# A change to a kernel

A Trainium2 kernel in raw Bass. Each change is traced through the code before it is run; then its result is given, and at the end why.

## The inputs

From the reference program:

~~~python
kernel_name = 'mk_gnn_resnorm_d2_gnn_r8_3acd85'
~~~

The reference program's inputs, by name, type and shape:

~~~text
x: float32 [12500, 32]
src: int32 [400000]
dst: int32 [400000]
edge_attr_32: float32 [400000, 32]
L0_gnn_W1: float32 [32, 32]
L0_gnn_att_s1: float32 [2, 16]
L0_gnn_att_d1: float32 [2, 16]
L0_gnn_b1: float32 [32]
L0_gnn_ea1: float32 [1]
L0_gnn_W2: float32 [32, 32]
L0_gnn_att_s2: float32 [2, 16]
L0_gnn_att_d2: float32 [2, 16]
L0_gnn_b2: float32 [32]
L0_gnn_W3: float32 [32, 32]
L0_gnn_att_s3: float32 [1, 32]
L0_gnn_att_d3: float32 [1, 32]
L0_gnn_b3: float32 [32]
L1_gnn_W1: float32 [96, 64]
L1_gnn_b1: float32 [64]
L1_gnn_W2: float32 [64, 32]
L1_gnn_b2: float32 [32]
~~~

## The kernel

This version passes the check below. Parts that the changes do not touch are left out, as marked.

~~~python
import concourse.bass as bass
from concourse import mybir
from contextlib import ExitStack
N_NODES, N_EDGES, F = 12500, 400000, 32
HID = 64
P = 128
NT = 98
NP = P * NT
NQ = 4
L = 512
SQ = 32
W = L // SQ
NB = 4
NI = 196 // NB
NC = 196
Q = NC * L
EP = NQ * Q
EL = EP + NP
ROW = F + 2
OW = F + 4
BIG = float(2 ** 126)
TU = 7
NU = NT // TU
# ... lines 24 to 27 left out
HALF = NC // 2
ROUND = float(3 * 2 ** 22)
def need(eng, sem, value):
    if isinstance(value, int) and value <= 0:
        return
    eng.wait_ge(sem, value)
def build(nc, I, out):
# ... lines 35 to 37 left out
    with ctx:
        ctx.enter_context(nc.allow_non_contiguous_dma(reason="small parameter and index loads"))
        def dram(name, shape, dt):
            return nc.dram_tensor(name, shape, dt, kind="Internal").ap()
        def sb(name, shape, dt=fp32):
            return ctx.enter_context(nc.sbuf_tensor(name, shape, dt))
        def sem(name):
            return ctx.enter_context(nc.semaphore(name))
        def view(t, offset, dims, parts=P, p0=0):
            row = 1
            for n in t.shape[1:]:
                row *= n
            return bass.AP(tensor=t, offset=offset + p0 * row, ap=[[row, parts]] + dims)
        dstp = I["dst"]
        rrow = dram("rrow", (EP, 1), bf16)
        startd = dram("startd", (NP + P,), fp32)
# ... lines 54 to 60 stand in the diff
        ones = sb("ones", [P, P])
        qsel = sb("qsel", [P, P], bf16)
        nid = sb("nid", [P, NT])
        x_nm = sb("x_nm", [P, NT, F])
        x1_nm = sb("x1_nm", [P, NT, F])
        idx_all = sb("idx_all", [P, NC + NB, W], i32)
        start_nm = sb("start_nm", [P, NT])
        end_nm = sb("end_nm", [P, NT])
        has_nm = sb("has_nm", [P, NT])
        hasb_nm = sb("hasb_nm", [P, NT])
        cross_nm = sb("cross_nm", [P, NT, 3])
        last_nm = sb("last_nm", [P, NT], i32)
        scat_nm = sb("scat_nm", [P, NT], i32)
        tmp_a = sb("tmp_a", [P, NT])
# ... lines 75 to 84 stand in the diff
        att_col = [sb(f"att_col{l}", [P, 1]) for l in range(3)]
        w_as = [sb(f"w_as{l}", [P, P]) for l in range(3)]
        same_head = [sb(f"same_head{h}", [P, P]) for h in (1, 2)]
        ad_sel = sb("ad_sel", [NQ, 2, P])
        w_node = [sb(f"w_node{l}", [P, 4, ROW]) for l in range(3)]
# ... lines 90 to 98 stand in the diff
        d0f = sb("d0f", [112, TU])
        rowbuf = sb("rowbuf", [P, 2, TU, L], i32)
        rowidx = sb("rowidx", [P, 2, TU], i32)
        nid_half = sb("nid_half", [P, NT])
        sign_sum = sb("sign_sum", [P, NT])
# ... lines 104 to 110 stand in the diff
        r_sb = [sb(f"r_sb{b}", [P, L]) for b in range(2)]
        adf = [sb(f"adf{b}", [P, L]) for b in range(2)]
        u_sb = sb("u_sb", [P, L])
        pc = sb("pc", [P, L])
        mb = [sb(f"mb{b}", [P, L + 1]) for b in range(2)]
        s_b = [sb(f"s_b{b}", [P, L]) for b in range(2)]
# ... lines 117 to 124 stand in the diff
        sidx = [sb(f"sidx{b}", [P, TU], i32) for b in range(2)]
        ng = [sb(f"ng{b}", [P, TU, OW]) for b in range(2)]
# ... lines 127 to 138 left out
        std = sb("std", [P, TU])
        xn = [sb(f"xn{b}", [P, TU, F]) for b in range(2)]
# ... lines 141 to 151 stand in the diff
            "cnta", "cntb", "pdiag", "pbc", "ready", "wpe", "ticks2", "tickl")}
        E = {n: sem("e_" + n) for n in (
            "ld0", "ld1", "pr", "rs", "pad", "tin", "adf", "pas", "u", "lm", "mbc", "mb", "mn", "dif", "exp",
# ... lines 155 to 161 stand in the diff
        def tick(eng, which):
            eng.sem_inc(S[which], 1)
        block = ctx.enter_context(nc.Block())
        def chunk_rows(rows, v):
            t = rows.rearrange("(v p j) w -> v p (j w)", p=P, j=W)
            return t[v, :, :] if isinstance(v, int) else t[bass.ds(v, 1), :, :].rearrange("v p k -> (v p) k")
        def chunk_tile(t, k):
            row = 1
            for n in t.shape[1:]:
                row *= n
            return bass.AP(tensor=t, offset=0, ap=[[row, P], [1, k]])
        def quarters(rows, v):
# ... lines 174 to 181 stand in the diff
            n_par = [0]
            def par(o, i):
                eng.dma_start(o, i).then_inc(S["par"], 16)
                n_par[0] += 1
            eng.dma_start(d0i[:, :], bass.AP(tensor=dstp.tensor, offset=LEAD, ap=[[TU * L, 112], [L, TU]])).then_inc(S["d0"], 16)
            for k in range(8):
                at = k * HALF * L
                eng.dma_start(dt_[:, k, :], bass.AP(tensor=dstp.tensor, offset=LEAD + at - 1, ap=[[L, HALF], [1, L + 1]]))\
                   .then_inc(S["tiles"], 16)
            eng.dma_start(headidx[:, :], bass.AP(tensor=dstp.tensor, offset=LEAD, ap=[[Q, NQ], [1, 1]])).then_inc(S["hd"], 16)
            eng.wait_ge(S["const"], 4)
            for l in range(3):
                par(w_in[l][:, :], I[f"L0_gnn_W{l + 1}"])
                par(bias[l][:, :], I[f"L0_gnn_b{l + 1}"].partition_broadcast(P))
                att_s, att_d = I[f"L0_gnn_att_s{l + 1}"], I[f"L0_gnn_att_d{l + 1}"]
                heads, ch = att_d.shape
                for q in range(NQ):
                    par(att_col[l][q * F:(q + 1) * F, :], att_s.rearrange("a (c b) -> (a c) b", b=1))
                for h in range(2):
                    o = w_att[l][h * ch:(h + 1) * ch, F + h:F + h + 1] if heads == 2 else w_att[l][:, F + h:F + h + 1]
# ... lines 202 to 218 stand in the diff
            eng.wait_ge(S["startw"], 32)
            eng.dma_start(end_nm[:, :], startd[1:NP + 1].rearrange("(p t) -> p t", t=NT)).then_inc(S["endr"], 16)
            eng.wait_ge(S["rw"], 1)
            for k in range(8):
                at = (k % 2) * HALF * NQ * L + (k // 2) * L
                eng.dma_start(bass.AP(tensor=rrow.tensor, offset=at, ap=[[NQ * L, HALF], [1, L]]), rbf[:, k, :]).then_inc(S["rw"], 16)
            def load_r(v, b, s):
                eng.dma_start(r_in[b][:, :], quarters(rrow, v)).then_inc(s, 16)
            def load_gat(layer, v, b):
# ... lines 228 to 230 left out
                eng.dma_start(ad[b][:, :, :].rearrange("q e h -> q (e h)"), quarters(aux[0:EP, :], v)).then_inc(E[f"ld{b}"], 16)
                load_r(v, b, E[f"ld{b}"])
            wide_v = auxx.rearrange("(p e) c -> p (e c)", p=P)
            def node(step):
                n0 = step * NU
                if step:
                    if step < 4:
                        src = bass.AP(tensor=state.tensor, offset=(EP - NQ * L + L - 1) * OW, ap=[[0, P], [L * OW, 3], [1, OW]])
                        for b in range(2):
                            eng.wait_ge(E[f"st{b}"], done_st(step - 1))
                        eng.dma_start(ends[:, :, :], src).then_inc(D["ends"], 16)
                    else:
                        src = bass.AP(tensor=vmax.tensor, offset=(EP - NQ * L + L - 1) * F, ap=[[0, P], [L * F, 3], [1, F]])
                        for b in range(2):
                            eng.wait_ge(M[f"st{b}"], done_st(0))
# ... lines 246 to 267 stand in the diff
                eng.wait_ge(D["head"], 16 * (step + 1))
                for b in range(2):
                    eng.wait_ge(D[f"s{b}"], (step + 1) * NU // 2 * TU * 16)
                if step < 3:
# ... lines 272 to 278 stand in the diff
                node(layer)
                if layer == 0:
# ... lines 281 to 283 left out
                def steps(v, b):
                    if not isinstance(v, int) or v + 2 < NC:
# ... lines 286 to 292 stand in the diff
                steps(1, 1)
                fill_x(0)
                with eng.Fori(1, NC // 2 - 1) as i:
                    steps(i * 2, 0)
                    steps(i * 2 + 1, 1)
                    fill_x(i)
# ... lines 299 to 309 stand in the diff
            load_mlp(0, 0)
            load_mlp(1, 1)
            load_mlp(2, 0)
            load_mlp(3, 1)
            with eng.Fori(1, NI - 1) as i:
                for k in range(NB):
                    load_mlp(i * NB + k, k % 2)
            for v in range(NC - NB, NC):
                load_mlp(v, v % 2)
            node(4)
            eng.wait_ge(D["xn"], 5 * NU)
# ... lines 321 to 326 left out
            eng.wait_ge(S["fill"], 64)
            eng.wait_ge(S["wide"], NC // 2 * 16)
            for b in range(2):
                eng.wait_ge(M[f"st{b}"], done_st(0))
                eng.wait_ge(D[f"tst{b}"], TST[4])
        @block.gpsimd
        def _(eng):
# ... lines 334 to 336 left out
            eng.memset(wide[:, :], -BIG).then_inc(S["const"], 1)
            eng.memset(tail_f[:, :], float(EP)).then_inc(S["const"], 1)
            eng.iota(nid[:, :], pattern=[[1, NT]], base=0, channel_multiplier=NT,
                     allow_small_or_imprecise_dtypes=True).then_inc(S["const"], 1)
# ... lines 341 to 347 stand in the diff
            eng.affine_select(out=ident[:, :], in_=ident[:, :], compare_op=ALU.not_equal, fill=1.0,
                              base=0, pattern=[[-1, P]], channel_multiplier=1).then_inc(S["blk"], 1)
            eng.affine_select(out=qsel[:, :].rearrange("p (q f) -> p q f", q=NQ),
                              in_=qsel[:, :].rearrange("p (q f) -> p q f", q=NQ), compare_op=ALU.not_equal, fill=1.0,
                              base=0, pattern=[[-1, NQ], [0, F]], channel_multiplier=1).then_inc(S["blk"], 1)
            for h in range(2):
                o = ad_sel[:, h, :].rearrange("k (q a i) -> k q a i", q=NQ, a=2)
                eng.affine_select(out=o, in_=o, compare_op=ALU.not_equal, fill=1.0, base=-2 * h,
# ... lines 356 to 363 left out
            def search(u, b):
# ... lines 365 to 367 left out
                for t in range(TU):
                    eng.indirect_dma_start(rowbuf[:, b, t, :], None, dst_rows,
                                           bass.IndirectOffsetOnAxis(ap=rowidx[:, b, t:t + 1], axis=0)).then_inc(S[f"row{b}"], 16)
# ... lines 371 to 375 left out
            def gather_nodes(step, u, b):
                n = (step - 1) * NU + u
                need(eng, D["gidx"], n + 1)
                need(eng, D["xn"], step * NU + u - 1)
                tick(eng, "tickp")
                src = state if step < 4 else vmax
                for t in range(TU):
                    eng.indirect_dma_start(ng[b][:, t, 0:(OW if step < 4 else F)], None, src[:, :],
                                           bass.IndirectOffsetOnAxis(ap=gidx[b][:, t:t + 1], axis=0)).then_inc(D[f"g{b}"], 16)
# ... lines 385 to 397 stand in the diff
                if step:
                    for b in range(2):
                        if step < 4:
                            eng.wait_ge(E[f"st{b}"], done_st(step - 1))
                        else:
                            eng.wait_ge(M[f"st{b}"], done_st(0))
                if step == 0:
                    eng.wait_ge(S["fill"], 64)
                if step == 3:
                    eng.wait_ge(S["wide"], NC // 2 * 16)
                if step == 4:
                    gather_nodes(step, 0, 0)
                    gather_nodes(step, 1, 1)
                    with eng.Fori(1, NU // 2) as i:
                        gather_nodes(step, i * 2, 0)
                        gather_nodes(step, i * 2 + 1, 1)
                    return
                if step:
                    gather_nodes(step, 0, 0)
                    with eng.Fori(0, NU // 2 - 1) as i:
                        gather_nodes(step, i * 2 + 1, 1)
                        scatter_nodes(step, i * 2, 0)
                        gather_nodes(step, i * 2 + 2, 0)
                        scatter_nodes(step, i * 2 + 1, 1)
                    gather_nodes(step, NU - 1, 1)
                    scatter_nodes(step, NU - 2, 0)
                    scatter_nodes(step, NU - 1, 1)
                else:
                    with eng.Fori(0, NU // 2) as i:
                        scatter_nodes(step, i * 2, 0)
                        scatter_nodes(step, i * 2 + 1, 1)
                for b in range(2):
# ... lines 430 to 450 stand in the diff
            node(3)
            gather_pass(3)
            node(4)
        def gathered(pass_, i):
            return i * (W // 2 * 16) + (pass_ * NI + 1) * (W // 2 * 16)
        @block.tensor
        def _(eng):
# ... lines 458 to 467 left out
            def node(step):
                def rows(u, b):
                    n = step * NU + u
                    need(eng, D["xn"], n + 1)
                    need(eng, D["xt"], n)
                    for k, t in enumerate((0, TU - 4)):
                        last = eng.transpose(p_t[:, k * P:(k + 1) * P],
                                             xn[b][:, t:t + 4, :].rearrange("p t f -> p (t f)"), ident[:, :])
                    last.then_inc(D["pt"], 1)
# ... lines 477 to 484 stand in the diff
                with eng.Fori(1, NU // 2) as i:
                    rows(i * 2, 0)
                    rows(i * 2 + 1, 1)
            def restart_row(b):
                return eng.matmul(p_r[b][:, :], qsel[0:NQ, :], r_in[b][:, :], start=True, stop=True)
            for layer in range(3):
                node(layer)
                def front(i, k):
                    v, b = i * NB + k, k % 2
                    n = v + layer * NC
                    need(eng, E[f"ld{b}"], (v - b) * 16 + (layer * NC * 16 + 32))
                    need(eng, E["mn"], n - 1)
                    tick(eng, "tickt")
                    restart_row(b).then_inc(E["pr"], 1)
                    need(eng, E["adf"], n)
                    for h in range(2):
                        last = eng.matmul(p_ad[:, :], ad_sel[:, h, :], view(ad[b], h, [[2, L]], parts=NQ), start=(h == 0), stop=(h == 1))
                    last.then_inc(E["pad"], 1)
                def source(i, k):
# ... lines 504 to 507 left out
                    eng.matmul(p_as[:, :], w_as[layer][:, :], h_sb[b][:, :], start=True, stop=True).then_inc(E["pas"], 1)
                front(0, 0)
                front(0, 1)
                source(0, 0)
                for k in range(2, NB):
                    front(0, k)
                    source(0, k - 1)
                with eng.Fori(1, NI) as i:
                    for k in range(NB):
# ... lines 517 to 553 stand in the diff
                return eng.activation(o, i, ACT.Copy)
            eng.dma_start(idx_all[:, :, :], I["src"]).then_inc(S["src"], 16)
            eng.wait_ge(S["samples"], 1)
            with eng.Fori(0, NU) as i:
                for t in range(TU):
                    one = lambda x: x[:, bass.ds(i * TU + t, 1)]
                    eng.activation(view(x1_nm, 2 * SAMPLES, [[1, SAMPLES]]), view(x1_nm, SAMPLES, [[1, SAMPLES]]), ACT.Sign,
                                   scale=-1.0, bias=one(nid_half), accum_out=one(sign_sum)).then_inc(S["sums"], 1)
                    eng.wait_ge(S["sums"], i * TU + (t + 1))
            eng.wait_ge(S["src"], 16)
            for k in range(NB):
                copy(idx[k][:, :], idx_all[:, k, :]).then_inc(S["aidx"], 1)
            eng.wait_ge(S["par"], N_PAR * 16)
            eng.activation(ea_s[:, 1:2], ea_s[:, 0:1], ACT.Tanh).then_inc(S["act0"], 1)
            def next_idx(v, k):
                src = idx_all[:, v + NB, :] if isinstance(v, int) else idx_all[:, bass.ds(v + NB, 1), :].rearrange("p c k -> p (c k)")
                copy(idx[k][:, :], src).then_inc(S["aidx"], 1)
            def node(step):
                def indices(u, b, which):
                    t, src = (gidx, last_nm) if which == "gidx" else (sidx, scat_nm)
# ... lines 574 to 580 left out
                def math(u, b):
                    n = step * NU + u
                    m = n - NU
                    if step in (1, 2, 3):
                        need(eng, D["dif"], m + 1)
# ... lines 586 to 588 left out
                        need(eng, D["zmin"], m + 1)
                        eng.activation(e_sb[:, :, :], z2[:, :, :], ACT.Exp).then_inc(D["zexp"], 1)
# ... lines 591 to 605 stand in the diff
                    math(u, b)
                if step == 0:
                    for u in range(2):
                        both(u, u)
                    with eng.Fori(1, NU // 2) as i:
# ... lines 611 to 628 left out
            for layer in range(3):
# ... lines 630 to 632 left out
                def restart(i, k):
# ... lines 634 to 637 left out
                    copy(r_sb[b][:, :], p_r[b][:, :]).then_inc(E["rs"], 1)
# ... lines 639 to 643 left out
                def exps(i, k):
                    n = i * NB + (layer * NC + k)
                    need(eng, E["dif"], n + 1)
                    eng.activation(xw[:, 0, :], xw[:, 0, :], ACT.Exp).then_inc(E["exp"], 1)
                    eng.activation(pc[:, :], xw[:, 1, :], ACT.Exp).then_inc(E["exp"], 1)
                def ends_out(i, k):
# ... lines 650 to 653 left out
                    copy(view(o_sb[b], F, [[2, 2], [OW, W], [1, 2]]), view(dm_t, 0, [[W * SQ, 2], [SQ, W], [16, 2]])).then_inc(E["dm"], 1)
# ... lines 655 to 657 left out
                    eng.dma_start(chunk_rows(state, v), chunk_tile(o_sb[b], W * OW)).then_inc(E[f"st{b}"], 16)
# ... lines 659 to 678 left out
            node(3)
            def rs(v, b):
# ... lines 681 to 690 stand in the diff
                eng.dma_start(chunk_rows(vmax, v), chunk_tile(o_sb[b], W * F)).then_inc(M[f"st{b}"], 16)
            def mlp(i, k, refill=True):
# ... lines 693 to 701 stand in the diff
            for k in range(NB):
                mlp(0, k)
            with eng.Fori(1, NI - 1) as i:
# ... lines 705 to 708 left out
            store(NC - 1, 1)
            node(4)
        @block.vector
        def _(eng):
# ... lines 713 to 730 left out
            for a in range(TU):
                last = v_.tensor_scalar(view(x1_nm, a * 112, [[1, 112]], parts=112), ident[0:112, 0:112], d0f[:, a:a + 1], None, ALU.mult)
            last.then_inc(S["pdiag"], 1)
# ... lines 734 to 737 left out
            def find_row(u, b, base):
# ... lines 739 to 741 left out
                v_.tensor_scalar(cnt_a[:, b, :], sums, 0.5, SAMPLES / 2 - 1, ALU.mult, ALU.add).then_inc(S["tickv"], 1)
# ... lines 743 to 745 left out
                v_.tensor_scalar(rowidx[:, b, :], cnt_a[:, b, :], float(LEAD // L), None, ALU.add).then_inc(S["cnta"], 1)
            def count_b(u, b, base):
                need(eng, S[f"row{b}"], (u - b) * (TU * 8) + TU * 16)
                tick(eng, "ticks2")
                for t in range(TU):
                    at = u * TU + t
# ... lines 752 to 756 left out
                v_.scalar_tensor_tensor(o, cnt_a[:, b, :], float(L), cnt_b[:, b, :], ALU.mult, ALU.add).then_inc(S["cntb"], 1)
                need(eng, S["cntb"], u + 1)
            def restarts(k, base):
# ... lines 760 to 762 left out
                v_.tensor_scalar(o, o, 2 * BIG, -BIG, ALU.mult, ALU.add).then_inc(S["tickv"], 1)
# ... lines 764 to 774 left out
            eng.wait_ge(S["par"], N_PAR * 16)
            for l in range(3):
# ... lines 777 to 779 left out
                last = v_.tensor_copy(w_att[l][:, 0:F], ident[0:F, 0:F])
            last.then_inc(S["wrep"], 1)
# ... lines 782 to 802 left out
            for q in range(NQ):
                last = v_.memset(rbf[0:1, 2 * q, 0:1], -BIG)
            last.then_inc(S["rw"], 1)
# ... lines 806 to 838 left out
            def node(step):
                n0 = step * NU
                K = CHAIN[step]
                base0 = nchain[0]
                def chunk(u, b):
# ... lines 844 to 849 left out
                    def part(t, w=None):
                        if w is None:
                            return t[:, u * TU:(u + 1) * TU] if isinstance(u, int) else t[:, bass.ds(u * TU, TU)]
                        return t[:, u * TU:(u + 1) * TU, :] if isinstance(u, int) else t[:, bass.ds(u * TU, TU), :]
                    n = n0 + u
                    if step:
                        need(eng, D[f"g{b}"], ((step - 1) * NU // 2) * TU * 16 + ((u - b) * (TU * 8) + TU * 16))
                        if isinstance(u, int) and u == 0:
                            eng.wait_ge(D["ends"], 16 * step)
                        tick(eng, "ticks2")
# ... lines 860 to 873 stand in the diff
                    G = ng[b]
                    def coef(i):
                        return view(k4, i * 2 * TU, [[2, TU], [1, 2], [0, 16]])
                    if step < 4:
                        lk(v_.tensor_copy(m4[:, 0, :, :], G[:, :, F + 2:OW]))
                        cr = part(cross_nm, 1)
                        cross_b = bass.AP(tensor=cr.tensor, offset=cr.offset, ap=[[NT * 3, P], [1, 3], [3, TU], [0, 2]])
                        lk(v_.tensor_tensor(m4[:, 1:4, :, :], cross_b, view(ends, F + 2, [[OW, 3], [0, TU], [1, 2]]), ALU.min))
                        lk(v_.tensor_reduce(nm[:, :, :].rearrange("p t h -> p (t h)"), view(m4, 0, [[1, 2 * TU], [2 * TU, 4]]), AX.X, ALU.max))
                        v_.tensor_tensor(m4[:, :, :, :].rearrange("p a t h -> p a (t h)"), m4[:, :, :, :].rearrange("p a t h -> p a (t h)"),
                                         view(nm, 0, [[0, 4], [1, 2 * TU]]), ALU.subtract).then_inc(D["dif"], 1)
# ... lines 885 to 904 left out
                    if step in (1, 2):
# ... lines 906 to 909 left out
                        v_.tensor_scalar(xn[b][:, :, :], z[:, :, :], -3.0, None, ALU.max).then_inc(D["xn"], 1)
# ... lines 911 to 928 left out
                    v_.tensor_scalar(row1[:, :], row1[:, :], 1.0 / F, LN_EPS, ALU.mult, ALU.add).then_inc(D["var"], 1)
                    need(eng, D["std"], (step - 3) * NU + u + 1)
                    lk(v_.reciprocal(row2[:, :], std[:, :]))
                    if step == 3:
                        lk(v_.tensor_tensor(xn[b][:, :, :], z[:, :, :], view(row2, 0, [[1, TU], [0, F]]), ALU.mult))
                        v_.tensor_copy(part(x1_nm, 1), xn[b][:, :, :]).then_inc(D["xn"], 1)
                    else:
                        v_.tensor_tensor(part(x1_nm, 1), z[:, :, :], view(row2, 0, [[1, TU], [0, F]]), ALU.mult).then_inc(D["xn"], 1)
# ... lines 937 to 944 left out
            for layer in range(3):
                node(layer)
# ... lines 947 to 949 left out
                def lead(i, k):
                    b = k % 2
# ... lines 952 to 958 stand in the diff
                    v_.tensor_tensor_scan(adf[b][:, :], r_sb[b][:, :], p_ad[:, :], adf[1 - b][:, L - 1:L], ALU.min, ALU.max).then_inc(E["adf"], 1)
                def logits(i, k):
                    b = k % 2
                    n = i * NB + (layer * NC + k)
                    need(eng, E["pas"], n + 1)
                    need(eng, E["adf"], n + 1)
                    v_.tensor_tensor(u_sb[:, :], adf[b][:, :], p_as[:, :], ALU.add).then_inc(E["u"], 1)
                    need(eng, E["u"], n + 1)
                    v_.scalar_tensor_tensor(xw[:, 0, :], u_sb[:, :], slope, u_sb[:, :], ALU.mult, ALU.max).then_inc(E["lm"], 1)
                    v_.tensor_copy(mb[b][:, 0:1], mb[1 - b][:, L:L + 1]).then_inc(E["mbc"], 1)
                    need(eng, E["lm"], n + 1)
                    need(eng, E["mbc"], n + 1)
                    v_.tensor_tensor_scan(mb[b][:, 1:L + 1], r_sb[b][:, :], xw[:, 0, :], mb[b][:, 0:1], ALU.min, ALU.max).then_inc(E["mb"], 1)
                    need(eng, E["mb"], n + 1)
                    v_.tensor_tensor(xw[:, 1, :], mb[b][:, 0:L], p_r[b][:, :], ALU.min).then_inc(E["mn"], 1)
                    need(eng, E["mn"], n + 1)
                    v_.tensor_tensor(xw[:, :, :], xw[:, :, :], view(mb[b], 1, [[0, 2], [1, L]]), ALU.subtract).then_inc(E["dif"], 1)
                def sums(i, k):
# ... lines 977 to 979 left out
                    v_.tensor_tensor_scan(d_b[b][:, :], pc[:, :], xw[:, 0, :], d_b[1 - b][:, L - 1:L], ALU.mult, ALU.add).then_inc(E["d"], 1)
                    need(eng, E["d"], n + 1)
                    v_.tensor_tensor(xw[:, 0, :], xw[:, 0, :], h_sb[b][:, :], ALU.mult).then_inc(E["ph"], 1)
                    need(eng, E["ph"], n + 1)
                    v_.tensor_tensor_scan(s_b[b][:, :], pc[:, :], xw[:, 0, :], s_b[1 - b][:, L - 1:L], ALU.mult, ALU.add).then_inc(E["s"], 1)
                    need(eng, E["dm"], n)
                    v_.transpose(dm_t[:, 0, :, :], view(d_b[b], 0, [[1, W], [W, SQ]])).then_inc(E["td"], 1)
                    v_.transpose(dm_t[:, 1, :, :], view(mb[b], 1, [[1, W], [W, SQ]])).then_inc(E["tm"], 1)
                    need(eng, E["s"], n + 1)
                    need(eng, E[f"st{b}"], (v - b) * 8 + layer * NC * 8)
                    v_.transpose(view(o_sb[b], 0, [[OW, W], [1, SQ]]), view(s_b[b], 0, [[1, W], [W, SQ]])).then_inc(E["ts"], 1)
# ... lines 991 to 1007 left out
            eng.wait_ge(E["ts"], 3 * NC)
            eng.wait_ge(E["tm"], 3 * NC)
# ... lines 1010 to 1031 stand in the diff
                need(eng, M[f"st{b}"], (v - b) * 8)
                v_.transpose(view(o_sb[b], 0, [[F, W], [1, SQ]]), view(s_b[b], 0, [[1, W], [W, SQ]])).then_inc(M["out"], 1)
            rows(0, 0)
            for k in range(NB):
                mlp(0, k)
            with eng.Fori(1, NI - 1) as i:
# ... lines 1038 to 1067 left out
~~~

## The check

Each version is built for the chip and then run in the instruction-level simulator with its race detector on. The run must end, and the outputs must be finite and agree with the reference within bounds. A version can fail by a data race, a semaphore race, a deadlock, NaN or inf, wrong values, a read of memory that it has not written, or a refusal by the build. The simulator fills memory that was never written with NaN and refuses most reads of bytes that still belong to an earlier tile. The race detector takes semaphore waits and drains, with what follows from them, as order. Queue order serves between TensorE's matmuls and transposes, except in the row-tile case below; on another engine it does not order a compute instruction's write after an earlier compute instruction's read, whatever the distance. It also counts as data races, when nothing orders them, two engines on one PSUM bank and 32-partition quadrant, reads included; two matmuls from different row tiles of one tiling mode into one bank and quadrant; and two Pool instructions in which different Q7 cores both read or both write the same 16 partitions, the cores being counted from each operand's start partition. A wait on an engine's compute instruction covers its earlier compute instructions. Most reads of SBUF or PSUM bytes last written under another tensor's name are refused, padding included.

## Change 1, to the kernel above

~~~diff
--- before.py
+++ after.py
@@ -54,7 +54,9 @@
         table = dram("table", (NP, F), fp32)
         adtable = dram("adtable", (NP, 2), fp32)
         aux = dram("aux", (EL, 2), fp32)
-        auxx = dram("auxx", (EL, F), fp32)
+        tablex = dram("tablex", (NP, HID), fp32)
+        adx = dram("adx", (NP, HID), fp32)
+        auxx = dram("auxx", (EL, HID), fp32)
         state = dram("state", (EP, OW), fp32)
         vmax = dram("vmax", (EP, F), fp32)
         ident = sb("ident", [P, P])
@@ -75,10 +77,10 @@
         tmp_b = sb("tmp_b", [P, NT])
         tmp_c = sb("tmp_c", [P, NT])
         tmp_d = sb("tmp_d", [P, NT])
-        wide = sb("wide", [P, 1617])
+        wide = sb("wide", [P, 2112])
         tail_f = sb("tail_f", [1, P])
         headidx = sb("headidx", [NQ, 1], i32)
-        headrow = sb("headrow", [NQ, ROW])
+        headrow = sb("headrow", [NQ, HID])
         w_in = [sb(f"w_in{l}", [F, F]) for l in range(3)]
         w_rep = [sb(f"w_rep{l}", [F, NQ, F]) for l in range(3)]
         w_att = [sb(f"w_att{l}", [F, ROW]) for l in range(3)]
@@ -90,9 +92,10 @@
         bias = [sb(f"bias{l}", [P, F]) for l in range(3)]
         bias2 = sb("bias_mlp", [P, F])
         ea_s = sb("ea_s", [P, 4])
-        w_hid = sb("w_hid", [P, 3, 2, P])
+        w_hid = sb("w_hid", [P, 2, P])
         w_out = sb("w_out", [P, 2, P])
-        b_hid = sb("b_hid", [P, 1])
+        w_x = sb("w_x", [P, 4, 2, HID])
+        b_hid = sb("b_hid", [P, 2])
         dt_ = sb("dt_", [HALF, 8, L + 1], i32)
         rbf = sb("rbf", [HALF, 8, L], bf16)
         d0i = sb("d0i", [112, TU], i32)
@@ -104,7 +107,7 @@
         cnt_a = sb("cnt_a", [P, 2, TU])
         cnt_b = sb("cnt_b", [P, 2, TU])
         idx = [sb(f"idx{k}", [P, W], i32) for k in range(NB)]
-        g = [sb(f"g{k}", [P, W, F]) for k in range(NB)]
+        g = [sb(f"g{k}", [P, W, HID]) for k in range(NB)]
         ad = [sb(f"ad{b}", [NQ, L, 2]) for b in range(2)]
         h_sb = [sb(f"h_sb{b}", [P, L]) for b in range(2)]
         r_in = [sb(f"r_in{b}", [NQ, L], bf16) for b in range(2)]
@@ -117,8 +120,10 @@
         d_b = [sb(f"d_b{b}", [P, L]) for b in range(2)]
         dm_t = sb("dm_t", [P, 2, W, SQ])
         o_sb = [sb(f"o_sb{b}", [P, W, OW]) for b in range(2)]
-        xd_in = [sb(f"xd_in{b}", [P, W, F]) for b in range(2)]
-        xs_t = [sb(f"xs_t{b}", [P, L]) for b in range(2)]
+        gx = g
+        xd_in = [sb(f"xd_in{b}", [P, W, HID]) for b in range(2)]
+        xds = [[adf[b], h_sb[b]] for b in range(2)]
+        pre = [pc, mb[0]]
         xe_t = [sb(f"xe_t{b}", [P, L]) for b in range(2)]
         hid = d_b
         gidx = [sb(f"gidx{b}", [P, TU], i32) for b in range(2)]
@@ -141,11 +146,14 @@
         xt = sb("xt", [P, 2, P])
         th = [sb(f"th{b}", [P, TU, F]) for b in range(2)]
         td = [sb(f"td{b}", [P, TU, 2]) for b in range(2)]
+        thx = [sb(f"thx{b}", [P, TU, HID]) for b in range(2)]
+        tdx = xd_in
         bank = [ctx.enter_context(nc.psum_tensor(f"bank{k}", [P, 512], fp32)) for k in range(6)]
         xw = ctx.enter_context(nc.psum_tensor("xw", [P, 2, 512], fp32))
         p_r, p_ad, p_as = bank[0:2], bank[2], bank[3]
-        p_hid, p_v, p_xd = (bank[4], bank[5]), bank[3], bank[2]
-        p_t, p_n = bank[0], bank[1]
+        p_hid, p_v = (bank[4], bank[5]), bank[3]
+        p_xd, p_xs = xw[:, 0, :], (bank[2][:, :], xw[:, 1, :])
+        p_t, p_n = bank[0], bank[1:3]
         S = {n: sem("q_" + n) for n in (
             "scat", "const", "par", "blk", "wide", "fill", "src", "tiles", "dve", "rw", "hd", "d0", "act0",
             "xload", "startw", "endr", "wrep", "wnode", "tickp", "tickv", "samples", "sums", "ticks", "tickt", "aidx", "row0", "row1",
@@ -155,7 +163,7 @@
             "d", "ph", "s", "ts", "td", "tm", "dm", "st0", "st1")}
         e_g = [[sem(f"e_g{k}{h}") for h in range(2)] for k in range(NB)]
         M = {n: sem("m_" + n) for n in (
-            "ld0", "ld1", "pr", "rs", "txd", "adf", "txs", "phid", "rel0", "rel1", "pv", "scan", "out", "st0", "st1")}
+            "ld0", "ld1", "pr", "rs", "txd", "xds", "pre", "txs", "z", "phid", "rel", "pv", "scan", "out", "st0", "st1")}
         D = {n: sem("n_" + n) for n in (
             "gidx", "sidx", "g0", "g1", "s0", "s1", "ends", "dif", "exp", "zmin", "zexp", "var", "std", "xn", "pt", "xt", "pn",
             "tb", "tst0", "tst1", "chain", "head", "headw", "out")}
@@ -174,8 +182,8 @@
             t = rows.rearrange("(v q l) w -> v q (l w)", q=NQ, l=L)
             return t[v, :, :] if isinstance(v, int) else t[bass.ds(v, 1), :, :].rearrange("v q k -> (v q) k")
         done_st = lambda layer: (layer + 1) * (NC // 2) * 16
-        N_PAR = 3 * 2 + 3 * 2 + 3 * 4 + 2 + 2 + 12 + 4
-        TST = [k * NU // 2 * 32 for k in range(4)] + [3 * NU // 2 * 32 + NU // 2 * 16]
+        N_PAR = 3 * 2 + 3 * 2 + 3 * 4 + 2 + 4 * 4
+        TST = [k * NU // 2 * 32 for k in range(5)]
         CHAIN = (0, 21, 19, 25, 17)
         @block.sync
         def _(eng):
@@ -202,17 +210,16 @@
                     par(o, att_d[h % heads:h % heads + 1, :].rearrange("a c -> c a"))
             par(bias2[:, :], I["L1_gnn_b2"].partition_broadcast(P))
             par(ea_s[:, 0:1], I["L0_gnn_ea1"].partition_broadcast(P))
-            for half in range(2):
-                par(b_hid[half * HID:(half + 1) * HID, :], I["L1_gnn_b1"].rearrange("(a b) -> a b", b=1))
-                for q in range(2):
-                    s = 2 * half + q
-                    for k in range(3):
-                        par(w_hid[s * F:(s + 1) * F, k, half, q * HID:(q + 1) * HID], I["L1_gnn_W1"][k * F:(k + 1) * F, :])
-                    par(w_out[q * HID:(q + 1) * HID, half, s * F:(s + 1) * F], I["L1_gnn_W2"])
+            for q in range(NQ):
+                at = slice(q * F, (q + 1) * F)
+                par(b_hid[at, :], I["L1_gnn_b1"].rearrange("(h k) -> k h", h=2))
+                par(w_hid[at, :, at], I["L1_gnn_W1"][2 * F:3 * F, :].rearrange("f (h k) -> f h k", h=2))
+                par(w_out[at, :, at], I["L1_gnn_W2"].rearrange("(h k) o -> k h o", h=2))
+                par(w_x[at, q, :, :], I["L1_gnn_W1"][0:2 * F, :].rearrange("(k f) o -> f k o", k=2))
             assert n_par[0] == N_PAR, n_par
             eng.dma_start(x_nm[:, :, :].rearrange("p t f -> p (t f)"), I["x"].rearrange("(p t) f -> p (t f)", t=NT)).then_inc(S["xload"], 16)
             for k in range(4):
-                eng.dma_start(aux[:, :].rearrange("(p e) c -> p (e c)", p=P)[:, k * 1617:(k + 1) * 1617], wide[:, :]).then_inc(S["fill"], 16)
+                eng.dma_start(aux[:, :].rearrange("(p e) c -> p (e c)", p=P)[:, k * 1617:(k + 1) * 1617], wide[:, 0:1617]).then_inc(S["fill"], 16)
             eng.wait_ge(S["ready"], 1)
             eng.dma_start(startd[0:NP].rearrange("(p t) -> p t", t=NT), start_nm[:, :]).then_inc(S["startw"], 16)
             eng.dma_start(startd[NP:].rearrange("(a b) -> a b", a=1), tail_f[:, :]).then_inc(S["startw"], 16)
@@ -246,22 +253,14 @@
                         eng.dma_start(ends[:, :, 0:F], src).then_inc(D["ends"], 16)
                 if step == 4:
                     return
-                tv = table.rearrange("(p t) c -> p (t c)", t=NT)
-                w = F * TU
+                w, w_d, h_tab, d_tab, h_src, d_src = (F, 2, table, adtable, th, td) if step < 3 else (HID, HID, tablex, adx, thx, tdx)
                 def store(u, b):
-                    if step < 3:
-                        need(eng, D["tb"], n0 + u + 1)
-                        tick(eng, "tickl")
-                        src = th[b][:, :, :].rearrange("p t c -> p (t c)")
-                        av = adtable.rearrange("(p t) c -> p (t c)", t=NT)
-                        eng.dma_start(av[:, u * (2 * TU):(u + 1) * (2 * TU)] if isinstance(u, int) else av[:, bass.ds(u * (2 * TU), 2 * TU)],
-                                      td[b][:, :, :].rearrange("p t c -> p (t c)")).then_inc(D[f"tst{b}"], 16)
-                    else:
-                        need(eng, D["xn"], n0 + u + 1)
-                        tick(eng, "tickl")
-                        src = xn[b][:, :, :].rearrange("p t c -> p (t c)")
-                    eng.dma_start(tv[:, u * w:(u + 1) * w] if isinstance(u, int) else tv[:, bass.ds(u * w, w)], src)\
-                       .then_inc(D[f"tst{b}"], 16)
+                    need(eng, D["tb"], n0 + u + 1)
+                    tick(eng, "tickl")
+                    for t, k, src in ((d_tab, w_d, d_src), (h_tab, w, h_src)):
+                        tv = t.rearrange("(p t) c -> p (t c)", t=NT)
+                        eng.dma_start(tv[:, u * (k * TU):(u + 1) * (k * TU)] if isinstance(u, int) else tv[:, bass.ds(u * (k * TU), k * TU)],
+                                      src[b][:, 0:TU, :].rearrange("p t c -> p (t c)")).then_inc(D[f"tst{b}"], 16)
                 with eng.Fori(0, NU // 2) as i:
                     store(i * 2, 0)
                     store(i * 2 + 1, 1)
@@ -272,7 +271,7 @@
                     eng.dma_start(bass.AP(tensor=aux.tensor, offset=0, ap=[[2 * L, NQ], [1, 2]]), headrow[:, 0:2])\
                        .then_inc(D["headw"], 16)
                 else:
-                    eng.dma_start(bass.AP(tensor=auxx.tensor, offset=0, ap=[[F * L, NQ], [1, F]]), headrow[:, 0:F])\
+                    eng.dma_start(bass.AP(tensor=auxx.tensor, offset=0, ap=[[HID * L, NQ], [1, HID]]), headrow[:, :])\
                        .then_inc(D["headw"], 16)
                 eng.wait_ge(D["headw"], 16 * (step + 1))
             for layer in range(3):
@@ -286,7 +285,7 @@
                         load_gat(layer, v + 2, b)
                 def fill_x(i):
                     if layer == 0:
-                        w = EL * F // P // (NC // 2)
+                        w = EL * HID // P // (NC // 2)
                         eng.dma_start(wide_v[:, i * w:(i + 1) * w] if isinstance(i, int) else wide_v[:, bass.ds(i * w, w)],
                                       wide[:, 0:w]).then_inc(S["wide"], 16)
                 steps(0, 0)
@@ -299,11 +298,10 @@
                 fill_x(NC // 2 - 1)
             node(3)
             def load_mlp(v, b):
-                need(eng, M["adf"], v - 1)
-                need(eng, M["phid"], v * 2 - 2)
+                need(eng, M["pre"], v * 2 - 2)
                 tick(eng, "tickl")
                 load_r(v, b, M[f"ld{b}"])
-                eng.dma_start(chunk_tile(xd_in[b], W * F), chunk_rows(auxx[0:EP, :], v)).then_inc(M[f"ld{b}"], 16)
+                eng.dma_start(chunk_tile(xd_in[b], W * HID), chunk_rows(auxx[0:EP, :], v)).then_inc(M[f"ld{b}"], 16)
                 e_ = I["edge_attr_32"]
                 eng.dma_start(xe_t[b][:, :], e_[v, :, :] if isinstance(v, int) else e_[bass.ds(v, 1), :, :].rearrange("v p l -> (v p) l"))\
                    .then_inc(M[f"ld{b}"], 16)
@@ -341,7 +339,7 @@
             eng.memset(same_head[1][:, :], 1.0)
             eng.memset(ad_sel[:, :, :], 0.0)
             eng.memset(same_head[0][:, :], 0.0).then_inc(S["blk"], 1)
-            for t in [w_hid, w_out] + w_att:
+            for t in [w_hid, w_out, w_x] + w_att:
                 eng.memset(t[tuple([slice(None)] * len(t.shape))], 0.0)
             eng.memset(headrow[:, :], 0.0).then_inc(S["const"], 1)
             eng.wait_ge(S["blk"], 3)
@@ -385,13 +383,10 @@
             def scatter_nodes(step, u, b):
                 n = step * NU + u
                 need(eng, D["sidx"], n + 1)
-                if step < 3:
-                    need(eng, D["tb"], n + 1)
-                else:
-                    need(eng, D["xn"], n + 1)
+                need(eng, D["tb"], n + 1)
                 tick(eng, "tickp")
                 for t in range(TU):
-                    o, i_ = (aux, td[b][:, t, :]) if step < 3 else (auxx, xn[b][:, t, :])
+                    o, i_ = (aux, td[b][:, t, :]) if step < 3 else (auxx, tdx[b][:, t, :])
                     eng.indirect_dma_start(o[:, :], bass.IndirectOffsetOnAxis(ap=sidx[b][:, t:t + 1], axis=0),
                                            i_, None).then_inc(D[f"s{b}"], 16)
             def node(step):
@@ -430,21 +425,22 @@
                     eng.wait_ge(D[f"tst{b}"], TST[step + 1])
                 if step == 0:
                     eng.wait_ge(S["hd"], 16)
-                t, w = (adtable, 2) if step < 3 else (table, F)
+                t, w = (adtable, 2) if step < 3 else (adx, HID)
                 if step:
                     eng.wait_ge(D["headw"], 16 * step)
                 eng.indirect_dma_start(headrow[:, 0:w], None, t[:, :],
                                        bass.IndirectOffsetOnAxis(ap=headidx[:, 0:1], axis=0)).then_inc(D["head"], 16)
-            def gather_edges(n, k):
+            def gather_edges(pass_, n, k):
                 need(eng, S["aidx"], n + 1)
                 tick(eng, "tickp")
                 for j in range(W):
-                    eng.indirect_dma_start(g[k][:, j, :], None, table[:, :],
+                    o, t = (g[k][:, j // 2, (j % 2) * F:(j % 2 + 1) * F], table) if pass_ < 3 else (gx[k][:, j, :], tablex)
+                    eng.indirect_dma_start(o, None, t[:, :],
                                            bass.IndirectOffsetOnAxis(ap=idx[k][:, j:j + 1], axis=0)).then_inc(e_g[k][j // (W // 2)], 16)
             def gather_pass(pass_):
                 with eng.Fori(0, NI) as i:
                     for k in range(NB):
-                        gather_edges(i * NB + (pass_ * NC + k), k)
+                        gather_edges(pass_, i * NB + (pass_ * NC + k), k)
             for layer in range(3):
                 node(layer)
                 gather_pass(layer)
@@ -477,8 +473,11 @@
                     need(eng, D["xt"], n + 1)
                     need(eng, D["tb"], n)
                     for k in range(2):
-                        last = eng.matmul(p_n[:, k * 4 * ROW:(k + 1) * 4 * ROW], xt[:, k, :],
-                                          w_node[step][:, :, :].rearrange("p t c -> p (t c)"), start=True, stop=True)
+                        if step < 3:
+                            o, w = p_n[k][:, 0:4 * ROW], w_node[step][:, :, :].rearrange("p t c -> p (t c)")
+                        else:
+                            o, w = p_n[k][:, :], w_x[:, :, :, :].rearrange("p t k c -> p (t k c)")
+                        last = eng.matmul(o, xt[:, k, :], w, start=True, stop=True)
                     last.then_inc(D["pn"], 1)
                 rows(0, 0)
                 rows(1, 1)
@@ -517,37 +516,29 @@
                         front(i, k)
                         source(i - (k == 0), (k - 1) % NB)
                 source(NI - 1, NB - 1)
-            eng.wait_ge(E["dif"], 3 * NC)
+            node(3)
             def front(v, b):
                 need(eng, M[f"ld{b}"], (v - b) * 24 + 48)
                 need(eng, M["rs"], v - 1)
                 tick(eng, "tickt")
                 restart_row(b).then_inc(M["pr"], 1)
-            def middle(v, b):
-                need(eng, M["adf"], v + 1)
-                need(eng, M["txs"], v + 1)
                 for h in range(2):
-                    need(eng, M[f"rel{h}"], v)
-                    for k, t in enumerate((xs_t[b][:, :], adf[b][:, :], xe_t[b][:, :])):
-                        last = eng.matmul(p_hid[h][:, :], w_hid[:, k, h, :], t, start=(k == 0), stop=(k == 2))
-                    last.then_inc(M["phid"], 1)
+                    need(eng, M["pre"], v * 2 + (h - 1))
+                    eng.matmul(p_hid[h][:, :], w_hid[:, h, :], xe_t[b][:, :], start=True, stop=True).then_inc(M["phid"], 1)
+            def back(v):
                 need(eng, M["scan"], v)
                 for h in range(2):
-                    need(eng, M[f"rel{h}"], v + 1)
+                    need(eng, M["rel"], v * 2 + (h + 1))
                     last = eng.matmul(p_v[:, :], w_out[:, h, :], hid[h][:, :], start=(h == 0), stop=(h == 1))
                 last.then_inc(M["pv"], 1)
             front(0, 0)
             front(1, 1)
-            middle(0, 0)
-            front(2, 0)
-            middle(1, 1)
-            with eng.Fori(1, NC // 2 - 1) as i:
+            back(0)
+            with eng.Fori(1, NC // 2) as i:
                 for b in range(2):
-                    front(i * 2 + (b + 1), 1 - b)
-                    middle(i * 2 + b, b)
-            front(NC - 1, 1)
-            middle(NC - 2, 0)
-            middle(NC - 1, 1)
+                    front(i * 2 + b, b)
+                    back(i * 2 + (b - 1))
+            back(NC - 1)
         @block.scalar
         def _(eng):
             def copy(o, i):
@@ -591,15 +582,16 @@
                     if step in (3, 4):
                         need(eng, D["var"], (step - 3) * NU + u + 1)
                         eng.activation(std[:, :], row1[:, :], ACT.Sqrt).then_inc(D["std"], 1)
-                    if step < 3:
+                    if step < 4:
                         need(eng, D["pt"], n + 1)
                         copy(xt[:, :, :], p_t[:, 0:2 * P].rearrange("p (a b) -> p a b", a=2)).then_inc(D["xt"], 1)
                         need(eng, D["pn"], n + 1)
                         need(eng, D[f"tst{b}"], TST[step] + (u - b) * (16 if step < 3 else 8))
                         need(eng, D[f"s{b}"], (step * NU // 2) * TU * 16 + (u - b) * (TU * 8))
-                        for t, a, w in ((th, 0, F), (td, F, 2)):
-                            copy(t[b][:, 0:4, :], view(p_n, a, [[ROW, 4], [1, w]]))
-                            last = copy(t[b][:, 4:TU, :], view(p_n, 5 * ROW + a, [[ROW, 3], [1, w]]))
+                        row = ROW if step < 3 else 2 * HID
+                        for t, a, w in ((th, 0, F), (td, F, 2)) if step < 3 else ((thx, 0, HID), (tdx, HID, HID)):
+                            copy(t[b][:, 0:4, :], view(p_n[0], a, [[row, 4], [1, w]]))
+                            last = copy(t[b][:, 4:TU, :], view(p_n[1], row + a, [[row, 3], [1, w]]))
                         last.then_inc(D["tb"], 1)
                 def both(u, b):
                     indices(u, b, "sidx")
@@ -681,10 +673,12 @@
                 need(eng, M["pr"], v + 1)
                 need(eng, M["scan"], v - 1)
                 copy(r_sb[b][:, :], p_r[b][:, :]).then_inc(M["rs"], 1)
-            def rel(v, b):
-                need(eng, M["phid"], v * 2 + 1)
-                need(eng, M["pv"], v)
-                eng.activation(hid[0][:, :], p_hid[0][:, :], ACT.Relu, bias=b_hid[:, 0:1]).then_inc(M["rel0"], 1)
+            def rel(v):
+                for h in range(2):
+                    need(eng, M["z"], v * 2 + (h + 1))
+                    if h == 0:
+                        need(eng, M["pv"], v)
+                    eng.activation(hid[h][:, :], p_xs[h], ACT.Relu, bias=b_hid[:, h:h + 1]).then_inc(M["rel"], 1)
             def store(v, b):
                 need(eng, M["out"], v + 1)
                 tick(eng, "ticks")
@@ -693,9 +687,10 @@
                 v, b = i * NB + k, k % 2
                 if not isinstance(v, int) or v + 1 < NC:
                     rs(v + 1, 1 - b)
-                rel(v, b)
                 if refill:
+                    need(eng, M["txs"], v * 2 + 2)
                     next_idx(v, k)
+                rel(v)
                 if not isinstance(v, int) or v > 0:
                     store(v - 1, 1 - b)
             rs(0, 0)
@@ -860,14 +855,8 @@
                     if step == 4:
                         need(eng, D["xn"], n)
                         tick(eng, "ticks2")
-                    if step < 3:
+                    if step < 4:
                         need(eng, D["pt"], n - 1)
-                    elif step == 3:
-                        need(eng, D[f"tst{b}"], TST[step] + (u - b) * (16 if step < 3 else 8))
-                        need(eng, D[f"s{b}"], (step * NU // 2) * TU * 16 + (u - b) * (TU * 8))
-                        if isinstance(u, int) and u < 2:
-                            need(eng, D["pt"], 3 * NU)
-                        tick(eng, "ticks2")
                     if step == 0:
                         v_.tensor_copy(xn[b][:, :, :], part(x_nm, 1)).then_inc(D["xn"], 1)
                         return 0
@@ -952,7 +941,7 @@
                     n = i * NB + (layer * NC + k)
                     for h in range(2):
                         eng.wait_ge(e_g[k][h], gathered(layer, i))
-                    v_.transpose(view(h_sb[b], 0, [[1, W], [W, SQ]]), g[k][:, :, :]).then_inc(E["tin"], 1)
+                    v_.transpose(view(h_sb[b], 0, [[1, W], [W, SQ]]), view(g[k], 0, [[F, W], [1, F]])).then_inc(E["tin"], 1)
                     need(eng, E["rs"], n + 1)
                     need(eng, E["pad"], n + 1)
                     need(eng, E["adf"], n)
@@ -1010,22 +999,33 @@
             node(3)
             def rows(v, b):
                 need(eng, M[f"ld{b}"], (v - b) * 24 + 48)
-                need(eng, M["adf"], v)
-                need(eng, M["phid"], v * 2 - 2)
-                v_.transpose(view(p_xd, 0, [[1, W], [W, SQ]]), xd_in[b][:, :, :]).then_inc(M["txd"], 1)
-                need(eng, M["rs"], v + 1)
-                need(eng, M["txd"], v + 1)
-                v_.tensor_tensor_scan(adf[b][:, :], r_sb[b][:, :], p_xd[:, :], adf[1 - b][:, L - 1:L], ALU.min, ALU.max).then_inc(M["adf"], 1)
+                for h in range(2):
+                    need(eng, M["xds"], v * 2 + h)
+                    v_.transpose(view(xw, 0, [[1, W], [W, SQ]]), xd_in[b][:, :, h * F:(h + 1) * F]).then_inc(M["txd"], 1)
+                    if h == 0:
+                        need(eng, M["rs"], v + 1)
+                        need(eng, M["pre"], v * 2)
+                    need(eng, M["txd"], v * 2 + (h + 1))
+                    v_.tensor_tensor_scan(xds[b][h][:, :], r_sb[b][:, :], p_xd, xds[1 - b][h][:, L - 1:L], ALU.min, ALU.max).then_inc(M["xds"], 1)
+                for h in range(2):
+                    need(eng, M["phid"], v * 2 + (h + 1))
+                    need(eng, M["xds"], v * 2 + (h + 1))
+                    need(eng, M["z"], v * 2 + (h - 1))
+                    v_.tensor_tensor(pre[h][:, 0:L], xds[b][h][:, :], p_hid[h][:, :], ALU.add).then_inc(M["pre"], 1)
             def mlp(i, k, more=True):
                 v, b = i * NB + k, k % 2
                 for h in range(2):
                     eng.wait_ge(e_g[k][h], gathered(3, i))
-                v_.transpose(view(xs_t[b], 0, [[1, W], [W, SQ]]), g[k][:, :, :]).then_inc(M["txs"], 1)
+                for h in range(2):
+                    need(eng, M["rel"], v * 2 + (h - 1))
+                    o = view(bank[2], 0, [[1, W], [W, SQ]]) if h == 0 else view(xw, L, [[1, W], [W, SQ]])
+                    v_.transpose(o, gx[k][:, :, h * F:(h + 1) * F]).then_inc(M["txs"], 1)
+                for h in range(2):
+                    need(eng, M["txs"], v * 2 + (h + 1))
+                    need(eng, M["pre"], v * 2 + (h + 1))
+                    v_.tensor_tensor(p_xs[h], pre[h][:, 0:L], p_xs[h], ALU.add).then_inc(M["z"], 1)
                 if more:
                     rows(v + 1, 1 - b)
-                need(eng, M["phid"], v * 2 + 2)
-                need(eng, M["pv"], v)
-                v_.tensor_scalar(hid[1][:, :], p_hid[1][:, :], b_hid[:, 0:1], 0.0, ALU.add, ALU.max).then_inc(M["rel1"], 1)
                 need(eng, M["pv"], v + 1)
                 v_.tensor_tensor_scan(s_b[b][:, :], r_sb[b][:, :], p_v[:, :], s_b[1 - b][:, L - 1:L], ALU.min, ALU.max).then_inc(M["scan"], 1)
                 need(eng, M["scan"], v + 1)
~~~

### Trace

1. Hunks, in order.
- DRAM: `tablex`, `adx` [NP,64] are added; `auxx` goes to 64 columns.
- SBUF: `wide` 2112, `headrow` 64, `w_hid` [P,2,P], new `w_x`, `b_hid` [P,2], `g` [P,16,64], `gx = g`, `xd_in` [P,16,64], `xs_t` removed, `xds` on `adf`/`h_sb`, `pre` on `pc`/`mb[0]`, new `thx`, `tdx = xd_in`.
- PSUM: `p_n = bank[1:3]`; `p_xd` is xw bank 0; `p_xs` is bank 2 and xw bank 1.
- Semaphores: M gains `xds`, `pre`, `z`, `rel`; `N_PAR` and `TST` change.
- Sync: parameter loads, `fill`, node stores (step 3 now two DMAs on `tst{b}`), head row, `fill_x`, `load_mlp`.
- Pool: memset of `w_x`, scatter of `tdx` after `tb`, head gather from `adx`, edge gathers by pass.
- PE: `w_x` matmuls, `node(3)`, MLP `front`/`back`.
- ACT: xt/tb block for step 3, `rel`, later `next_idx`.
- Vector: `pt` wait for step 3, other waits removed, `h_sb` transpose view, new `rows` and `mlp`.

2. Constants. `N_PAR` = 6+6+12+2+16 = 42. The loops give 6 (W, b), 12 (att_col), 6 (w_att), 2, and 4 per q over four q. Equal. EL = 401408+12544 = 413952; `EL * HID // P // 98` = 2112, the width of `wide`. `aux` needs 4*1617 = 6468 = EL*2/128, taken as `wide[:, 0:1617]`.

3. Space. The printed tensors add up to about 207364 bytes per partition (among them rowbuf 28672, dt_ 16416, g 16384, idx_all 12800, x_nm and x1_nm 12544 each, wide 8448, rbf, ad and xd_in 8192 each, thx 3584). About 208 KiB is usable, leaving about 5,500. Twelve tensor lines are left out; `ends`, `m4`, `nm`, `k4`, `z`, `z2`, `e_sb`, `row1` and `row2` account for about 3680. The total cannot be formed exactly. This is a residual risk and not a finding.

4. Weights. `w_x[at, q, :, :]` receives [32,2,64]: rows q*32.. feed columns of t=q, k, c. `xt[:, k, :]` has rows (t f). The matmul gives 4*2*64 = 512 columns, one bank. k=1 starts at t=3, and the copy skips one row (`row + a`, row 128), giving t=4..6. W1 rows 0:32 go to source and 32:64 to destination, as before. `w_x` is zeroed before `headrow`'s const increment, and the loads wait `S["const"], 4`.

5. Do the new node banks collide with edge banks? `p_n[1]` is bank 2, read by the `adf` scan. PE node writes wait `D["xn"]`, a Vector increment later than all edge reads, and Vector waited `E["rs"]` for ACT's reads of `p_r`. In the other direction, MLP `front(1,1)` writes bank 1, whose last reader is ACT's `tb` copy. It waits `M["ld1"]`, issued by Sync after `need(eng, D["tb"], n0 + u + 1)` for every unit. Closed.

6. ACT in step 3. Unit u copies into `thx[b]` and `tdx[b]`. Readers of those bytes are two Sync DMAs (`d_src` and `h_src`, each +16 on `tst{b}`) and seven scatters on `s{b}`. The guard printed is `need(eng, D[f"tst{b}"], TST[step] + (u - b) * (16 if step < 3 else 8))`. TST[3] = 3*14//2*32 = 672.
- u=0, b=0: threshold 672, all of steps 0 to 2. Right.
- u=2, b=0: threshold 688. Unit 0 posts 32 in total, so 704 is required.
- u=8, b=0: threshold 704+32 = 736, where four earlier units have 4*32 = 128 to post, so 800 is required.
- u=12, b=0: 768 against 864; u=13, b=1: 768 against 864.
The factor 8 suited the one DMA per unit in step 3 before; the store now posts 32 per unit in step 3 as in the others.

7. Could another wait cover the difference? The next line waits on `s{b}` at (u-b)*56 above the base, i.e. 112 per unit, complete for the scatters. Those are Pool DMAs and read `tdx`; they say nothing of Sync's two stores. Pool waits `tst{b}` only after its scatter loops. `D["pt"]`, `D["xt"]`, `D["pn"]` and `D["var"]` come from PE, ACT and Vector. Vector's own step-3 `tst` wait was removed, and it would have had the old factor too. Sync waits nothing about its stores between units. Nothing orders ACT's copy of unit 2 after unit 0's `tablex` store.

8. What does the wait at 688 see? Both unit 0 stores are issued back to back on Sync and increment one semaphore. The Trainium skill's page on DMA states that completion is not FIFO per issuing engine, and that two DMAs in flight on one semaphore can fill one another's count. So 16 may come from the `adx` store, the `tablex` store, or a mixture. That is a wait different increments can meet. If the first is taken to have met it, the copy into `thx[0]` then writes bytes the `tablex` store may still be reading: a data race behind the same wait. In steps 0 to 2 the factor 16 makes the threshold the full total, with nothing later in flight, because unit u's stores wait for its `tb`.

9. Final count and head. Pool waits `TST[4]` = 896 = 4*7*32, matching 32 per unit. `load_mlp(0, 0)` overwrites `xd_in[0]`, alias of `tdx`; Sync has waited `D["head"]`, which follows Pool's `tst` waits, and the `s{b}` totals. Closed.

10. MLP by hand. v=0: `front` writes banks 4 and 5; `rows` transposes into xw bank 0, waits `txd` 1, scans into `xds[0][0]`, waits `xds` 1, repeats for h=1, then `pre` waits `phid`. v=2: `xds[0]` is rewritten after `need(eng, M["pre"], v * 2)`. `front(1,1)` precedes `back(0)`, so `rows(1)` gets `phid` before Vector waits `pv` 1; no cycle. The adds and scans each take one PSUM tensor input. The transpose to `p_xs[h]` waits `rel` 2v+h-1, the previous reading of that bank. `next_idx` waits `txs` 2v+2, so `g[k]` is read before its refill. For v=195 `refill` and `more` lie in left-out calls.

11. Weighing. The step-3 `tst{b}` threshold is short on every schedule from u=2 on, long before the MLP. The wait itself is met first, with two DMAs able to satisfy it; the data race on `thx` follows immediately. The forecast is a semaphore race, with a data race as the second candidate and lack of space as a lesser one.

Verdict before the run: it fails with a semaphore race (chance of passing: 5 in 100).

### Result

The version failed with a semaphore race.

~~~text
SemaphoreRace: Activation (I-4512) waits for semaphore $201 n_tst0 >= 688, which can be met by SP (I-453) (incremented it to 688) and also by SP (I-454) (incremented it to 704): on hardware the wait may pass after either.
~~~

## Trying a fix

Step 6 found it: for unit 2 `688` is 672 plus 2 times 8, half of what unit 0 posts on `n_tst0`; its two SP stores, I-453 and I-454, reach 688 and 704. The wait by I-4512 needs 704, so the factor must be 16 in step 3 too.

~~~diff
--- before.py
+++ after.py
@@ -587,5 +587,5 @@
                         copy(xt[:, :, :], p_t[:, 0:2 * P].rearrange("p (a b) -> p a b", a=2)).then_inc(D["xt"], 1)
                         need(eng, D["pn"], n + 1)
-                        need(eng, D[f"tst{b}"], TST[step] + (u - b) * (16 if step < 3 else 8))
+                        need(eng, D[f"tst{b}"], TST[step] + (u - b) * 16)
                         need(eng, D[f"s{b}"], (step * NU // 2) * TU * 16 + (u - b) * (TU * 8))
                         row = ROW if step < 3 else 2 * HID
~~~

Unit 2 now waits for 704 and unit 12 for 864, the full totals of the earlier stores. The next stores on that semaphore follow the unit's own `tb`, hence this wait, so no later increment can meet it and none is missing. Buffers and counts stay as they were. The remaining risk is a fault hidden in the MLP pass, whose bank and semaphore order closes on recounting, or in left-out calls. Chance of passing: 84 in 100.

The patched version passed the check.

The run confirms that a factor of 16 removes the ambiguous wait and that no second fault stood behind it in the check; the patched version was not run on a chip. The patch cures the fault: ACT now waits for both stores of every earlier unit of the same `b` before it refills `thx[b]` and `tdx[b]`. It gives up no part of the change, and adds no order beyond what those buffers need.

## Why change 1 failed

The rule that decides the case is that an increment which a wait does not count, but which could stand in for one that it does count, must be ordered after the wait, or after the increments that the wait does count. Here the wait for 688 counts one of unit 0's two stores, and the other is ordered in neither way. The rule comes from the message and from the Trainium skill's DMA page: completion is not FIFO per issuing engine, and DMAs sharing a semaphore can fill one another's count.

Before the change, step 3 issued one store per unit, so 8 per step of `u` was the full count, and Vector held that wait before it rewrote `xn[b]`. ACT's block ran only for `step < 3`, with 16.

By that same page a chip is exposed too: ACT may overwrite `thx[0]` or `tdx[0]` while a store still reads it. No version was run on a chip, so wrong bytes there were not observed.

The trace in hindsight. The forecast was right. Step 6 decided it, and steps 7 and 8 excluded the other waits and named the ambiguous increments.

One small slip: step 1 says "later `next_idx`". The diff moves it ahead of `rel(v)`, behind a new wait on `txs`.

Step 3's sum rested partly on left-out tensor lines. The run reached the simulator, so space is settled. The patched version bears out the closures in steps 5, 9 and 10, since it differs only in the factor. The data race on `thx` in step 8 follows from the same short wait; the patched version does not have it.

To carry over. When a change adds a second DMA per unit on a shared semaphore, recompute every wait on that semaphore, the per-unit factor as well as the base constants, and check that each threshold covers every DMA whose buffer is about to be reused, and that any increment it leaves out is ordered after the wait or after the increments it counts.
